# A change to a kernel

A Trainium2 kernel in raw Bass. Each change is traced through the code before it is run; then its result is given, and at the end why.

## The inputs

From the reference program:

~~~python
kernel_name = 'mk_perceiver_d1_seqx_r2_0a805f'
~~~

The reference program's inputs, by name, type and shape:

~~~text
x: float32 [64, 32, 512]
ctx_768: float32 [64, 257, 384]
L0_xattn_w_q: float32 [512, 1024]
L0_xattn_w_k: float32 [384, 1024]
L0_xattn_w_v: float32 [384, 1024]
L0_xattn_w_o: float32 [1024, 512]
L0_xattn_b_o: float32 [512]
L0_attn_w_attn: float32 [512, 1536]
L0_attn_w_proj: float32 [512, 512]
L0_attn_decay_raw: float32 [16]
L0_ffn_w1: float32 [512, 2048]
L0_ffn_b1: float32 [2048]
L0_ffn_w2: float32 [2048, 512]
L0_ffn_b2: float32 [512]
~~~

## The kernel

This version passes the check below. Parts that the changes do not touch are left out, as marked.

~~~python
from contextlib import ExitStack
import concourse.bass as bass
from concourse import mybir
F32 = mybir.dt.float32
F32R = mybir.dt.float32r
F16 = mybir.dt.float16
BF16 = mybir.dt.bfloat16
ALU = mybir.AluOpType
ACT = mybir.ActivationFunctionType
AX = mybir.AxisListType.X
P = 128
BANK = 512
QUAD = 32
HI, LO = 0, 1
# ... lines 15 to 17 left out
B, T, C = 64, 32, 512
S, CC = 257, 384
HX, DX = 16, 64
HS, DS = 16, 32
F = 2048
ROWS = B * T
INNER = HX * DX
DMA = 16
class Room:
# ... lines 27 to 32 left out
    def sb(self, name, shape, dt=F32, side=None):
        return self.stack.enter_context(self.nc.sbuf_tensor(f"{self.name}_{name}", shape, dt, side=side))
# ... lines 35 to 40 left out
    def sems(self, *names):
        made = [self.nc.alloc_semaphore(name=f"{self.name}_{n}") for n in names]
        self.used += made
        return made
    def sem_ring(self, name, n):
        return self.sems(*[f"{name}{i}" for i in range(n)])
def f32(ap):
    return ap.bitcast(F32)
# ... lines 49 to 55 left out
def make_identity(e, ident, ready):
    e.memset(ident[:], 0.0).then_inc(ready, 1)
# ... lines 58 to 61 left out
class Scaled:
    def __init__(self, room, ident, ident_ready, banks, moments, z=(), parts=None, side=None, first=()):
        self.ident, self.ident_ready, self.banks, self.moments = ident, ident_ready, banks, moments
        self.first = first
        tiles = moments.shape[1]
        self.parts = parts or [(0, tiles)]
# ... lines 68 to 70 left out
        self.steps, self.rooted, self.chain, self.turned, self.hi, self.lo = room.sems(
# ... lines 72 to 86 left out
    def guard(self, e, j=0):
        at = self.part(j)
        e.tensor_scalar(self.safe[:, at], self.moments[:, at, 1], EPS, None, ALU.add).then_inc(self.steps, 1)
    def finish(self, e, j=0):
        at, n = self.part(j), 7 * j
        safe, inv, corr = self.safe[:, at], self.inv[:, at], self.corr[:, at]
        e.wait_ge(self.rooted, j + 1)
        e.reciprocal(inv, self.std[:, at]).then_inc(self.steps, 1)
        e.wait_ge(self.steps, n + 2)
        e.tensor_tensor(corr, inv, inv, ALU.mult).then_inc(self.steps, 1)
        e.wait_ge(self.steps, n + 3)
        e.tensor_tensor(corr, corr, safe, ALU.mult).then_inc(self.steps, 1)
        e.wait_ge(self.steps, n + 4)
        e.tensor_scalar(corr, corr, -0.5, 1.5, ALU.mult, ALU.add).then_inc(self.steps, 1)
        e.tensor_scalar(self.minus[:, at], self.moments[:, at, 0], -1.0, None, ALU.mult).then_inc(self.steps, 1)
        e.wait_ge(self.steps, n + 5)
        e.tensor_tensor(inv, inv, corr, ALU.mult).then_inc(self.steps, 1)
    def prepare(self, e, j=0):
        self.guard(e, j)
        self.finish(e, j)
    def root(self, e, j=0):
        e.wait_ge(self.steps, 7 * j + 1)
        e.activation(self.std[:, self.part(j)], self.safe[:, self.part(j)], ACT.Sqrt).then_inc(self.rooted, 1)
    def scale(self, e, i, x):
        for j, (first, _) in enumerate(self.parts):
            if i == first:
                e.wait_ge(self.steps, 7 * (j + 1))
        if not self.place and i >= max(len(self.z), len(self.first)):
            e.wait_ge(self.turned, i - len(self.z) + 1)
        e.tensor_scalar(self.home(i), x, self.minus[:, i:i + 1], self.inv[:, i:i + 1],
                        ALU.add, ALU.mult).then_inc(self.chain, 1)
    def turn(self, e, i):
        bank, z = self.bank(i), self.home(i)
        if i == 0:
            e.wait_ge(self.ident_ready, 2)
        e.wait_ge(self.chain, i + 1)
# ... lines 123 to 127 left out
    def high(self, e, i, zt, row):
        bank = self.bank(i).rearrange("p (k r) -> p k r", k=C // P)
        e.wait_ge(self.turned, i + 1)
        e.activation(zt[:, HI, :, row:row + P], bank, ACT.Copy).then_inc(self.hi, 1)
    def low(self, e, i, zt, row):
        bank = self.bank(i).rearrange("p (k r) -> p k r", k=C // P)
        e.wait_ge(self.hi, i + 1)
        e.tensor_tensor(zt[:, LO, :, row:row + P], bank, f32(zt[:, HI, :, row:row + P]),
                        ALU.subtract).then_inc(self.lo, 1)
class FirstRows:
    def __init__(self, nc, stack, ident, ident_ready, moments):
        room = stack.enter_context(Room(nc, "p4a"))
        self.group, self.early = 256, 4
        self.zts = room.ring("zt", 2, [P, 2, C // P, self.group], F32R)
        self.xs = room.ring("x", 3, [P, C])
        self.x_in = room.sem_ring("x_in", 3)
        self.norm = Scaled(room, ident, ident_ready, [], moments, z=[room.sb("z", [P, C])[:]],
                           parts=[(0, self.early), (self.early, ROWS // P)])
# ... lines 146 to 148 left out
class FirstProducts:
    def __init__(self, nc, stack, ident, ident_ready, moments):
        room = stack.enter_context(Room(nc, "p5a"))
# ... lines 152 to 154 left out
        self.norm = Scaled(room, ident, ident_ready, [], moments, parts=[(0, self.early), (self.early, ROWS // P)],
                           side="right")
        self.w_in, = room.sems("w_in")
        self.late_in = room.sem_ring("late_in", 3)
def cross_attention(nc, kept, stack, ident, ident_ready, x_rows, w_q, w_k, w_v, w_o, b_o, ctx_dram, q_dram, o_dram,
                    x1_dram, moments, w_attn, w_proj, w_1, w_2, ffn_dram):
    G = 512
    NR, NQ, KT, NM = G // P, ROWS // G, C // P, INNER // P
    GB = 8
    GR = GB * T
    KC = CC // P
    SP = S // P
# ... lines 167 to 173 left out
    KO, NX = INNER // P, GR // P
    EARLY = 6
    with Room(nc, "p2") as room:
        def carve(within, name, shape, dt=F32):
            return within.enter_context(nc.sbuf_tensor(f"p2_{name}", shape, dt))
        with ExitStack() as first:
            wq = carve(first, "wq", [P, 2, KT, INNER], F32R)
            zts = [carve(first, f"zt{i}", [P, 2, KT, G], F32R) for i in range(2)]
            xs = [carve(first, f"x{i}", [P, C])[:] for i in range(4)]
            raw = [carve(first, f"raw{i}", [P, INNER])[:] for i in range(3)]
            wkr = carve(first, "wk_raw", [P, KC, INNER])
        with ExitStack() as second:
            qo = carve(second, "qo", [P, 2, KC, GB, HX, T], F32R)
        wattn = carve(kept, "wattn", [P, 2, KT, 3 * C], F32R)
        wproj = carve(stack, "wproj", [P, 2, KT, C], F32R)
        ahead = FirstRows(nc, stack, ident, ident_ready, moments)
        third = room.stack
# ... lines 191 to 196 stand in the diff
            quad = carve(second, "quad", [P, 2, 2, GR], F32R)
            ctx_in = [carve(second, f"ctx_in{i}", [P, SP, CC]) for i in range(2)]
            odd_in = carve(second, "odd_in", [P, CC])
            ctx = [carve(second, f"ctx{i}", [P, 2, SP, CC], F32R) for i in range(2)]
            ctxt = [carve(second, f"ctxt{i}", [P, 2, KC, KEYS], F32R) for i in range(2)]
            probt = [carve(second, "probt0", [P, 2, SP, ROW], F32R)]
            with ExitStack() as boundaries:
                carve(boundaries, "others", [P, 3 * ROW])
                o_first = carve(boundaries, "o_out", [P, 2, GR])
            probt.append(carve(second, "probt1", [P, 2, SP, ROW], F32R))
        w_raw = [carve(third, f"w_raw{i}", [P, C]) for i in range(4)]
        wo_late = carve(third, "wo_late", [P, 2, KO - EARLY, C], F32R)
        o_early, o_late = (carve(third, f"o_in{i}", [P, KO, GR]) for i in range(2))
        os_early, bias = carve(third, "o0", [P, 2, KO, GR], F32R), carve(third, "bias", [P, C])
        carve(third, "rest", [P, 384])
        with ExitStack() as second:
            wv = carve(second, "wv", [P, KC, HX, 2, DX], F32R)
        os_late = carve(third, "o1", [P, 2, KO, GR], F32R)
        carve(third, "rest_of_wv", [P, 2048])
# ... lines 216 to 254 left out
        def turned_behind(b):
            return [b + 2] if b % GB == GB - 1 and b + 2 < B else []
        b_out = [*b_mix, b_score[2]]
        b_x1 = [edge_bank(NG, j) for j in range(3)]
# ... lines 259 to 265 stand in the diff
        x_in, raw_in, q_out = (room.sem_ring(n, k) for n, k in (("x_in", 4), ("raw_in", 3), ("q_out", 3)))
        x_seen, wk_in, wq_hi, wq_pool, wq_dve, wv_hi, wv_lo = room.sems(
            "x_seen", "wk_in", "wq_hi", "wq_pool", "wq_dve", "wv_hi", "wv_lo")
        wk_turned, wk_hi, wk_lo = room.sems("wk_turned", "wk_hi", "wk_lo")
        projected, copied, lowered = room.sems("projected", "copied", "lowered")
        none_set, odds_got, odds_turned, odds_out = room.sems("none_set", "odds_got", "odds_turned", "odds_out")
        ctx_got, q_got, o_gone = (room.sem_ring(n, k) for n, k in (("ctx_got", 2), ("q_got", NQB), ("o_gone", 2)))
        blocks_got, = room.sems("blocks_got")
# ... lines 274 to 281 left out
        w_in, o_got, x1_got, x1_gone = (room.sem_ring(n, k) for n, k in (
# ... lines 283 to 287 left out
        for g in range(NG + 1):
            uses, order = [], []
            for kind, t in (("o", 0), ("o", 1), ("q", 0), ("q", 1), ("o", 2), ("q", 2), ("o", 3), ("q", 3)):
                if kind == "o" and g > 0:
                    order.append((kind, t, len(uses)))
# ... lines 293 to 313 left out
        def before_boundary(e, g, j):
            if j >= NE:
                bank_is_free(e, boundary[g][j - NE])
            elif j < 2 and g == 0:
                e.wait_ge(norm.lo, NQ * NR)
            elif j == 2 and g == 0:
                e.wait_ge(lowered, NQ * NM)
# ... lines 321 to 328 left out
            elif g == 0:
                e.wait_ge(lowered, NQ * NM - 4 + j - MIX + 1)
# ... lines 331 to 370 left out
        def high_block(e, k):
            e.wait_ge(w_in[buffer(k)], DMA * pieces(k))
            e.activation(blocks[k][1][:, HI], w_raw[buffer(k)][:], ACT.Copy).then_inc(w_hi, 1)
        def low_block(e, k):
            e.wait_ge(w_hi, k + 1)
            e.tensor_tensor(blocks[k][1][:, LO], w_raw[buffer(k)][:], f32(blocks[k][1][:, HI]),
                            ALU.subtract).then_inc(w_lo, 1)
# ... lines 378 to 385 left out
        def high_out(e, g, i):
# ... lines 387 to 391 left out
            e.activation(os_[g % 2][:, HI, two, :], o_in[g % 2][:, two, :], ACT.Copy).then_inc(os_hi, 1)
        def low_out(e, g, i, done):
            e.wait_ge(os_hi, KO // 2 * g + i + 1)
            two = slice(2 * i, 2 * i + 2)
            e.tensor_tensor(os_[g % 2][:, LO, two, :], o_in[g % 2][:, two, :], f32(os_[g % 2][:, HI, two, :]),
                            ALU.subtract).then_inc(done, 1)
        def weights_are_split(e, k):
            if k == 2:
                e.wait_ge(wq_dve, 1)
            else:
                e.wait_ge(wq_pool, (1, 2, 0, 3)[k])
        def scaled_at(g, m):
            return [(g + 1) * NR + m - 2] if g + 1 < NQ and 0 <= m - 2 < NR else []
        def turned_at(g, m):
            if g == 0:
                return [NR + 2 * (m - 4), NR + 2 * (m - 4) + 1] if m in (4, 5) else []
            return [(g + 1) * NR + m - 3] if g + 1 < NQ and 0 <= m - 3 < NR else []
        def sync(e):
            def load_x(i):
                if i >= 4:
# ... lines 412 to 420 stand in the diff
                e.dma_start(q_dram[HI, rows, cols], f32(q_hi[n % 3])).then_inc(q_out[n % 3], DMA)
                e.wait_ge(lowered, n + 1)
                e.dma_start(q_dram[LO, rows, cols], f32(q_lo[n % 3])).then_inc(q_out[n % 3], DMA)
            def load_blocks(b):
# ... lines 425 to 439 left out
            def load_queries(g, t):
                tile, cols = quads[t % NQB], slice(g * GR, (g + 1) * GR)
                if t == 0:
                    for i in range(3):
                        e.wait_ge(q_out[i], 2 * DMA * len(range(i, (g * GR // G + 1) * NM, 3)))
# ... lines 445 to 459 left out
            def store_ffn_block(j):
# ... lines 461 to 463 left out
                e.dma_start(ffn_dram[j, LO], w_raw[0][:]).then_inc(ffn_out, DMA)
            def store_values(g, t):
                e.wait_ge(o_whole, 2 * (g * NT + t + 1))
                e.dma_start(o_dram[2 * t * P:2 * (t + 1) * P, g * GR:(g + 1) * GR].rearrange(
# ... lines 468 to 478 stand in the diff
            e.dma_start(ctx_in[1][0:B, 0, :], ctx_dram[:, KEYS, :]).then_inc(odds_got, DMA)
            for k in range(KC):
                e.dma_start(ctx_in[1][0:B, 1, k * P:(k + 1) * P].rearrange("b (q c) -> b q c", q=NQD),
                            ctx_dram[:, KEYS, :].rearrange("b (q j c) -> j b q c", j=KC, c=QUAD)[k]).then_inc(
                                odds_got, DMA)
            for g in range(NQ):
                if g == 1:
                    for k in range(KC):
                        weights_are_split(e, k + 3 if k + 3 < KT else k)
                        e.dma_start(raw[k], w_v[k * P:(k + 1) * P, :]).then_inc(raw_in[k], DMA)
                for m in range(NM):
                    if g == NQ - 1 and m == FIRST_TWO[1][1] - 1:
                        load_blocks(1)
                    store_query(g * NM + m, g, m)
                    if m == NM - 2 and g + 2 < NQ:
# ... lines 494 to 548 left out
            for g in range(NG):
# ... lines 550 to 553 left out
                for n in range(g * NX, (g + 1) * NX):
# ... lines 555 to 558 left out
                    if n in loaded_at:
                        i = loaded_at[n]
                        e.wait_ge(x1_gone[i % 3], DMA * (i // 3 + 1))
                        if i >= 3:
                            e.wait_ge(ahead.norm.chain, i - 2)
                        e.dma_start(ahead.xs[i % 3][:], x1_dram[i * P:(i + 1) * P, :]).then_inc(ahead.x_in[i % 3], DMA)
        def gpsimd(e):
            def scale_rows(i):
                e.wait_ge(x_in[i % 4], DMA * (i // 4 + 1))
# ... lines 568 to 574 stand in the diff
                whole = plain[t % 2].rearrange("p (h b t) -> p h b t", h=2, b=GB)
                e.wait_ge(qo_hi, n * UNITS + ASIDE + 1)
                e.tensor_copy(hi, whole).then_inc(qo_mid, 1)
                e.wait_ge(qo_mid, n + 1)
                e.tensor_tensor(lo, whole, f32(hi), ALU.subtract).then_inc(qo_pool, 1)
            def low_value_weights(k):
                e.wait_ge(wv_hi, k + 1)
                e.tensor_tensor(wv[:, k, :, LO, :], raw[k].rearrange("p (h d) -> p h d", d=DX),
                                f32(wv[:, k, :, HI, :]), ALU.subtract).then_inc(wv_lo, 1)
            def shift(b):
                e.wait_ge(ctx_got[b % 2], DMA * (b // 2 + 1))
                e.wait_ge(odd_got, DMA * (b + 1))
                e.tensor_tensor(ctx_in[b % 2][:], ctx_in[b % 2][:], odd_in[:, None, :].to_broadcast(
                    [P, SP, CC]), ALU.subtract).then_inc(shifted, 1)
            def low_context(b):
                e.wait_ge(ctx_hi, b + 1)
                e.tensor_tensor(ctx[b % 2][:, LO], ctx_in[b % 2][:], f32(ctx[b % 2][:, HI]),
                                ALU.subtract).then_inc(ctx_lo, 1)
            def scale(b, tile):
                n = b * NT + tile
                e.wait_ge(inverted, n + 1)
                e.tensor_scalar(probs[n % 6][:, 0:KEYS], probs[n % 6][:, 0:KEYS], small[n % 4][:, 2:3], 1.0,
                                ALU.mult, ALU.mult).then_inc(normal, 1)
            def split_ffn_block(j):
                e.wait_ge(ffn_in, DMA * (j + 1))
                e.tensor_copy(w_raw[1][:].bitcast(F32R), w_raw[0][:]).then_inc(ffn_hi, 1)
                e.wait_ge(ffn_hi, j + 1)
# ... lines 602 to 607 stand in the diff
            for g in range(NQ):
                for m in range(NM):
                    for i in scaled_at(g, m):
                        scale_rows(i)
# ... lines 612 to 616 left out
            for b in range(B):
# ... lines 618 to 621 left out
                for tile in range(NT):
                    if tile == 2 and 0 < b % GB < GB - 1:
                        shift(b + 1)
                    scale(b, tile)
# ... lines 626 to 633 left out
            for n in range(NG * NX):
                e.wait_ge(x1_got[n % 3], DMA * (n // 3 + 1))
                e.tensor_tensor(x1s[n % 3][:], x1s[n % 3][:], bias[:], ALU.add).then_inc(biased, 1)
                if n in scaled_at_tile:
                    i = scaled_at_tile[n]
                    e.wait_ge(ahead.x_in[i % 3], DMA * (i // 3 + 1))
                    ahead.norm.scale(e, i, ahead.xs[i % 3][:])
        def tensor(e):
            def project(g, m):
                n, zt = g * NM + m, zts[g % 2]
                if n >= 4:
                    e.wait_ge(lowered, n - 3)
                accumulate(e, b_out[n % 4], [t for k in range(KT) for t in three(
                    lambda h, k=k: wq[:, h, k, m * P:(m + 1) * P],
                    lambda h, k=k: zt[:, h, k, :])]).then_inc(projected, 1)
            def project_first():
                for k in range(KT):
                    weights_are_split(e, k)
                    for m in range(4):
                        for n, (a, b) in enumerate(((HI, HI), (HI, LO), (LO, HI))):
                            made = e.matmul(b_out[m], wq[:, a, k, m * P:(m + 1) * P], zts[0][:, b, k, :],
# ... lines 655 to 660 stand in the diff
                if pair >= 2:
                    e.wait_ge(wk_lo, pair - 1)
                for k in range(KC):
                    made = e.transpose(b_wk[pair % 2][:, k * P:(k + 1) * P],
                                       wkr[:, k, pair * P:(pair + 1) * P], ident[:])
                made.then_inc(wk_turned, 1)
            def turn_odds():
                e.wait_ge(odds_got, (1 + KC) * DMA)
                e.wait_ge(wk_lo, NM)
                for s in range(2):
                    for k in range(KC):
                        made = e.transpose(b_turn[:, (s * KC + k) * B:(s * KC + k + 1) * B],
                                           ctx_in[1][0:B, s, k * P:(k + 1) * P], ident[0:B, 0:B])
# ... lines 674 to 719 left out
            def add_values(g, t, i, side, ks, bank):
                h, cols = 4 * t + 2 * i + side, slice(side * GR, (side + 1) * GR)
                for k in ks:
                    if h == 0:
                        e.wait_ge(out_lo, KC * (g * GB + GB - 1) + k + 1)
                    both, high = wv[:, k, h, :, :].rearrange("p s d -> p (s d)"), wv[:, k, h, HI, :]
# ... lines 726 to 749 left out
            def project_queries(g, t, j):
# ... lines 751 to 753 left out
                for m in range(KC):
# ... lines 755 to 758 left out
                    for i in range(2):
                        part = slice(i * GR, (i + 1) * GR)
                        for n, (a, b) in enumerate(((HI, HI), (HI, LO), (LO, HI))):
                            first = e.matmul(even[:, part], wk[top, a, 2 * t + i, cols], tile[top, b, i, :],
                                             start=n == 0, stop=n == 2)
                            second = e.matmul(odds[:, part], wk[low, a, 2 * t + i, cols], tile[low, b, i, :],
# ... lines 765 to 772 stand in the diff
                if g > 0:
                    e.wait_ge(norm.lo, NR * (g + 1))
                for m in range(4 if g == 0 else 0, NM):
                    project(g, m)
# ... lines 777 to 782 left out
            for g in range(NG + 1):
# ... lines 784 to 790 left out
                for b in range(g * GB, (g + 1) * GB):
                    first, second, last = b == g * GB, b == g * GB + 1, b == (g + 1) * GB - 1
                    scores(b, 0)
                    if second:
# ... lines 795 to 814 left out
            for g in range(NG):
                outs_are_split(e, g)
                for n in range(g * NX, (g + 1) * NX):
# ... lines 818 to 824 left out
                        lambda h, k=k: wo(k)[:, h, :])]).then_inc(put, 1)
                    if n in turned_at_tile:
                        if turned_at_tile[n] == 0:
                            after_boundary(e, NG, TURN)
                        ahead.norm.turn(e, turned_at_tile[n])
# ... lines 830 to 836 stand in the diff
                             ACT.Copy).then_inc(wv_hi, 1)
            def high_turned(b, part):
                if part == 0 and b == 0:
                    e.wait_ge(odds_out, 2)
                if part == 0 and b >= 2:
                    e.wait_ge(scored, NT * (b - 1))
# ... lines 843 to 846 left out
            def high_context(b):
                if b >= 2:
                    e.wait_ge(mixed, KC * (b - 1))
                if b == 0:
                    for i in range(3):
                        e.wait_ge(q_out[i], 2 * DMA * len(range(i, NQ * NM, 3)))
                e.wait_ge(shifted, b + 1)
                e.activation(ctx[b % 2][:, HI], ctx_in[b % 2][:], ACT.Copy).then_inc(ctx_hi, 1)
# ... lines 855 to 865 left out
            def high_probs(b, half):
# ... lines 867 to 871 left out
                e.activation(probt[b % 2][:, HI, :, half * 2 * P:(half + 1) * 2 * P],
                             probs_bank(b, half).rearrange("p (s r) -> p s r", s=SP), ACT.Copy).then_inc(probt_hi, 1)
# ... lines 874 to 877 left out
            def half_value(g, t, j):
# ... lines 879 to 881 left out
                for i, (low, high) in enumerate(((0, DX), (DX, 0))):
                    e.wait_ge(valued, 2 * n + i + 1)
                    e.activation(o_out[t % 2][low:low + DX, :, :].rearrange("p h r -> p (h r)"),
                                 edge_bank(g + 1, j + i)[high:high + DX, :], ACT.Copy).then_inc(o_half, 1)
            def high_query(g, t, j):
                if g > 0:
                    e.wait_ge(valued, ((g - 1) * NT + t + 1) * 2)
                for u in range(UNITS):
# ... lines 890 to 892 left out
                    if on_pool(n):
                        if g * NT + t >= 2:
                            e.wait_ge(qo_pool, g * NT + t - 1)
                        e.activation(plain[t % 2], bank, ACT.Copy).then_inc(qo_hi, 1)
                    else:
                        e.activation(
# ... lines 899 to 912 stand in the diff
                    if g == 0:
                        for i in turned_at(g, m):
                            norm.high(e, i, zts[1], i % NR * P)
                    e.wait_ge(projected, n + 1)
                    if n >= 3:
# ... lines 918 to 924 stand in the diff
                    if g == 1 and m >= NM - KC:
                        high_value_weights(m - (NM - KC))
                    if g == 1:
                        e.wait_ge(wk_turned, m + 1)
                        e.activation(wk[:, HI, m, :], b_wk[m % 2][:, 0:CC], ACT.Copy, scale=SCALE).then_inc(wk_hi, 1)
                    if g == 2 and m == 1:
                        e.wait_ge(odds_turned, 1)
                        e.activation(odd[:].rearrange("p k b -> p (k b)"), b_turn[:, 0:KC * B],
                                     ACT.Copy).then_inc(odds_out, 1)
                        e.activation(odd_minus[:].rearrange("p k b -> p (k b)"), b_turn[:, KC * B:2 * KC * B],
                                     ACT.Copy, scale=-1.0).then_inc(odds_out, 1)
                    for b, at in FIRST_TWO if g == NQ - 1 else ():
# ... lines 937 to 941 left out
            for g in range(NG + 1):
# ... lines 943 to 954 left out
                for b in range(g * GB, (g + 1) * GB):
                    first, second, last = b == g * GB, b == g * GB + 1, b == (g + 1) * GB - 1
# ... lines 957 to 988 left out
            for g in range(NG):
# ... lines 990 to 994 left out
                if g == 2:
                    ahead.norm.root(e, 0)
                for n in range(g * NX, (g + 1) * NX):
                    if n in turned_at_tile:
                        ahead.norm.high(e, turned_at_tile[n], *ahead.place(turned_at_tile[n]))
        def vector(e):
            def stats(i):
                e.wait_ge(x_in[i % 4], DMA * (i // 4 + 1))
                e.bn_stats(x_stats[i % 2][:], xs[i % 4]).then_inc(x_seen, 1)
                e.wait_ge(x_seen, 2 * i + 1)
# ... lines 1005 to 1011 stand in the diff
                        e.wait_ge(odds_out, 2)
                    elif k == 0 and b % GB == 2:
                        after_boundary(e, b // GB, TURN)
# ... lines 1015 to 1020 left out
            def low_turned(b, part):
                e.wait_ge(ctxt_hi, KC * b + part + 2)
                for k in (0, 1) if part == 0 else (2,):
                    e.scalar_tensor_tensor(
                        out=ctxt[b % 2][:, LO, k, :], in0=b_turn[:, (k % 2) * KEYS:(k % 2 + 1) * KEYS],
                        scalar=odd_minus[:, k, b:b + 1], in1=f32(ctxt[b % 2][:, HI, k, :]), op0=ALU.add,
                        op1=ALU.subtract).then_inc(ctxt_lo, 1)
# ... lines 1028 to 1038 left out
            def low_probs(b, half):
# ... lines 1040 to 1042 left out
                hi, lo = (probt[b % 2][:, s, :, half * 2 * P:(half + 1) * 2 * P] for s in (HI, LO))
                e.tensor_tensor(lo, probs_bank(b, half).rearrange("p (s r) -> p s r", s=SP), f32(hi),
                                ALU.subtract).then_inc(probt_lo, 1)
            def low_mix(b, m):
                e.wait_ge(out_hi, KC * b + m + 1)
                hi, lo = (qo[:, s, m, b % GB, :, :].rearrange("p h t -> p (h t)") for s in (HI, LO))
                e.scalar_tensor_tensor(out=lo, in0=b_mix[m], scalar=odd[:, m, b:b + 1], in1=f32(hi),
                                       op0=ALU.add, op1=ALU.subtract).then_inc(out_lo, 1)
# ... lines 1051 to 1056 left out
            def low_query(g, t, j):
                for u in range(UNITS):
                    n, m, side = (g * NT + t) * UNITS + u, u // 2, u % 2
                    if on_pool(n):
                        continue
                    e.wait_ge(qo_hi, n + 1)
                    hi, lo = (qo[:, s, m, :, 4 * t + side:4 * t + side + 3:2, :].rearrange(
                        "p b h t -> p h b t") for s in (HI, LO))
# ... lines 1065 to 1075 stand in the diff
            low_query_weights(2)
# ... lines 1077 to 1083 stand in the diff
                    if g == 0:
                        for i in turned_at(g, m):
                            norm.low(e, i, zts[1], i % NR * P)
                    if 0 < g < NQ - 1 and m < 2:
                        for i in ((g + 1) * NR + 2 * m, (g + 1) * NR + 2 * m + 1):
# ... lines 1089 to 1099 stand in the diff
                    if g == 1:
                        e.wait_ge(wk_hi, m + 1)
                        e.scalar_tensor_tensor(out=wk[:, LO, m, :], in0=b_wk[m % 2][:, 0:CC], scalar=SCALE,
                                               in1=f32(wk[:, HI, m, :]), op0=ALU.mult,
                                               op1=ALU.subtract).then_inc(wk_lo, 1)
                    for b, at in FIRST_TWO if g == NQ - 1 else ():
# ... lines 1106 to 1110 left out
            for g in range(NG + 1):
# ... lines 1112 to 1123 left out
                for b in range(g * GB, (g + 1) * GB):
                    first, second, last = b == g * GB, b == g * GB + 1, b == (g + 1) * GB - 1
# ... lines 1126 to 1198 left out
def self_attention(nc, ahead, after, x1_dram, x1_gone, wattn, wproj, decay_raw, ffn_dram, x2_dram, x2_moments, ended):
    G = ahead.group
    NR, NT, KT = G // P, ROWS // P, C // P
    NB = P // T
    HG = P // DS
    NM = HS // HG
    SCALE = 1.0 / float(DS) ** 0.5
    parts = [slice(j * QUAD, (j + 1) * QUAD) for j in range(NB)]
    with Room(nc, "p4") as room:
        zts, xs, x_in, norm = ahead.zts, ahead.xs, ahead.x_in, ahead.norm
# ... lines 1209 to 1223 left out
        norm.banks = after.norm.banks = room.banks("turn", 1)
        after.norm.z = norm.z
        mm = room.banks("mm", 3)
        blocks = room.stack.enter_context(nc.psum_tensor("p4_bank_blocks", [P, NB, NM, HG, T], F32))
        y_in, y_out = (room.sem_ring(n, 3) for n in ("y_in", "y_out"))
# ... lines 1229 to 1254 left out
        def sync(e):
            def load_x(i):
                e.wait_ge(norm.chain, min(i - 2, NT))
                if i - 2 > NT:
                    e.wait_ge(after.norm.chain, i - 2 - NT)
# ... lines 1260 to 1264 left out
                e.dma_start(xs[i % 3][:], source).then_inc(x_in[i % 3], DMA)
# ... lines 1266 to 1294 left out
        def gpsimd(e):
            def scale_rows(i):
                e.wait_ge(x_in[i % 3], DMA * (i // 3 + 1))
# ... lines 1298 to 1303 left out
            def low_mix(t):
                i = t % 2
                e.wait_ge(y_hi, t + 1)
                e.tensor_tensor(yt[i][:, LO], y_raw[i][:].rearrange("p m j q -> p m (j q)"),
                                f32(yt[i][:, HI]), ALU.subtract).then_inc(y_lo, 1)
# ... lines 1309 to 1314 left out
            for t in range(NT + 1):
                if t < NT:
# ... lines 1317 to 1319 left out
                    e.tensor_tensor(s, s, st[:, 0, :, None].to_broadcast([P, HS, T]),
                                    ALU.subtract).then_inc(less, 1)
# ... lines 1322 to 1326 left out
                if t < NT:
                    e.wait_ge(p_hi, t + 1)
                    e.tensor_tensor(pt[t % 2][:, LO], flat[t % 2][:], f32(pt[t % 2][:, HI]),
                                    ALU.subtract).then_inc(p_lo, 1)
# ... lines 1331 to 1421 left out
        def scalar(e):
# ... lines 1423 to 1428 left out
            def high_slice(kind, s, tiles, seen, done):
# ... lines 1430 to 1433 left out
                e.activation(tiles[s // 2 % 2][:, HI, half, :].rearrange("p m r -> p (m r)"),
                             bank_of(kind, s), ACT.Copy).then_inc(done, 1)
            def high_values(n):
# ... lines 1437 to 1439 left out
                e.activation(vs[n % 4][:, HI, :], bank_of("v", n), ACT.Copy).then_inc(v_hi, 1)
            def high_mix(t):
# ... lines 1442 to 1445 left out
                e.activation(yt[i][:, HI], y_raw[i][:].rearrange("p m j q -> p m (j q)"),
                             ACT.Copy).then_inc(y_hi, 1)
# ... lines 1448 to 1462 left out
            for t in range(NT + 1):
# ... lines 1464 to 1474 left out
                if t:
# ... lines 1476 to 1479 left out
                    for h, part in enumerate(parts):
                        e.activation(y_raw[i][part].rearrange("p m j q -> p j m q"),
                                     blocks[part, :, :, h, :], ACT.Copy).then_inc(y_cut, 1)
                if t == NT - 2:
                    high_mix(t - 1)
                if t < NT:
# ... lines 1486 to 1488 left out
                    e.activation(pt[t % 2][:, HI], flat[t % 2][:], ACT.Copy).then_inc(p_hi, 1)
# ... lines 1490 to 1493 left out
        def vector(e):
            def low_slice(kind, s, tiles, seen, done):
# ... lines 1496 to 1498 left out
                e.tensor_tensor(lo, bank_of(kind, s), f32(hi), ALU.subtract).then_inc(done, 1)
            def low_values(n):
                e.wait_ge(v_hi, n + 1)
                e.tensor_tensor(vs[n % 4][:, LO, :], bank_of("v", n), f32(vs[n % 4][:, HI, :]),
                                ALU.subtract).then_inc(v_lo, 1)
# ... lines 1504 to 1525 left out
            e.scalar_tensor_tensor(out=tmp2[:], in0=dec[:], scalar=0.0, in1=tmp[:], op0=ALU.min,
                                   op1=ALU.subtract).then_inc(made, 1)
# ... lines 1528 to 1592 left out
def feed_forward(nc, ahead, w1, x2_gone, x2_dram, b_1, ffn_dram, b_2, out_rows):
    G = 512
    NR, NG = G // P, ROWS // G
    KT, KF = C // P, F // P
# ... lines 1597 to 1602 left out
    WIDE = 4
    NT = NG * KF
    with Room(nc, "p5") as room:
        norm = ahead.norm
# ... lines 1607 to 1612 left out
        xs = room.ring("x", 4, [P, C])
        zts = [ahead.zt, room.sb("zt", [P, 2, KT, G], F32R)]
# ... lines 1615 to 1623 left out
        w_in, x_in, y_gone = (room.sem_ring(n, k) for n, k in (("w_in", WIDE), ("x_in", 4), ("y_gone", 4)))
# ... lines 1625 to 1646 left out
        def x_is_in(e, kind, i):
            at = x_at[kind, i]
            e.wait_ge(x_in[at % len(xs)], DMA * (at // len(xs) + 1))
        norm.banks, norm.place = room.banks("turn", 1), lambda i: x_of("z", i)
        def sync(e):
            def load_block(k):
                if k >= WIDE:
                    e.wait_ge(w_in[k % WIDE], DMA * (k // WIDE))
                e.dma_start(f32(w2[:, :, k, :]), ffn_dram[F // C * KT + k].rearrange("s p c -> p s c")).then_inc(
                    w_in[k % WIDE], DMA)
            def load_x(n):
# ... lines 1658 to 1664 left out
                e.dma_start(x_of(kind, i), x2_dram[i * P:(i + 1) * P, :]).then_inc(x_in[n % len(xs)], DMA)
# ... lines 1666 to 1690 left out
        def gpsimd(e):
# ... lines 1692 to 1696 left out
            for n in range(NT):
                a, w, g0 = (x[n % SETS] for x in (a_, w_, g0_))
                e.wait_ge(gelu1, n + 1)
                e.tensor_tensor(a[:], a[:], g0[:], ALU.subtract).then_inc(sloped, 1)
# ... lines 1701 to 1703 left out
        def tensor(e):
            def up(n):
# ... lines 1706 to 1709 left out
                if n == 0:
                    e.wait_ge(ahead.w_in, KT * DMA)
                if g == 0 and f > 0 and f % KT == 0:
                    e.wait_ge(ahead.late_in[f // KT - 1], KT * DMA)
# ... lines 1714 to 1737 left out
        def scalar(e):
# ... lines 1739 to 1744 left out
            for n in range(NT + LAG):
# ... lines 1746 to 1750 left out
                if n < NT:
# ... lines 1752 to 1756 left out
                    e.activation(w[:], a[:], ACT.Relu, bias=last[:], scale=-1.0).then_inc(left, 1)
# ... lines 1758 to 1766 left out
        def vector(e):
# ... lines 1768 to 1770 left out
            def rest_of(n):
                w, v = w_[n % SETS], v_[n % SETS]
                e.wait_ge(snapped, n + 1)
                e.scalar_tensor_tensor(out=w[:], in0=v[:], scalar=SNAP, in1=w[:], op0=ALU.subtract,
                                       op1=ALU.subtract).then_inc(apart, 1)
# ... lines 1776 to 1782 left out
            def output(i):
                e.wait_ge(y_round, i + 1)
                x_is_in(e, "y", i)
                e.scalar_tensor_tensor(out=x_of("y", i), in0=sums[i % 2][:], scalar=MAGIC, in1=x_of("y", i),
                                       op0=ALU.subtract, op1=ALU.add).then_inc(y_done, 1)
            norm.prepare(e, 1)
            e.wait_ge(b1_in, DMA)
            for n in range(NT + LAG):
# ... lines 1791 to 1795 left out
                if 0 <= n - 2 < NT:
                    k = n - 2
                    e.wait_ge(h_hi, k + 1)
                    e.scalar_tensor_tensor(out=ht[k % SETS][:, LO, :], in0=m_[k % SETS][:], scalar=MAGIC,
                                           in1=f32(ht[k % SETS][:, HI, :]), op0=ALU.subtract,
                                           op1=ALU.subtract).then_inc(h_lo, 1)
# ... lines 1802 to 1833 left out
def build(nc, x, ctx_768, L0_xattn_w_q, L0_xattn_w_k, L0_xattn_w_v, L0_xattn_w_o, L0_xattn_b_o,
# ... lines 1835 to 1843 left out
    with ExitStack() as kept:
        x1_moments, x2_moments = (kept.enter_context(nc.sbuf_tensor(
            n, [P, ROWS // P, 2], F32)) for n in ("x1_moments", "x2_moments"))
        ident = kept.enter_context(nc.sbuf_tensor("ident", [P, P], F32))
        ident_ready = nc.alloc_semaphore(name="ident_ready")
# ... lines 1849 to 1860 left out
def kernel(**inputs):
# ... lines 1862 to 1867 left out
    for name in _INS:
        a = _np.ascontiguousarray(inputs[name])
        arrays[f"in_{name}_dram"] = a
        args.append(nc.dram_tensor(f"in_{name}_dram", a.shape, _mybir.dt.from_np(a.dtype), kind="ExternalInput").ap())
    for i, (shape, dtype) in enumerate(_OUTS):
        dt = _mybir.dt.from_np(_np.dtype(dtype))
        args.append(nc.dram_tensor(f"out_{i}_dram", shape, dt, kind="ExternalOutput").ap())
# ... lines 1875 to 1878 left out
~~~

## The check

Each version is built for the chip and then run in the instruction-level simulator with its race detector on. The run must end, and the outputs must be finite and agree with the reference within bounds. A version can fail by a data race, a semaphore race, a deadlock, NaN or inf, wrong values, a read of memory that it has not written, or a refusal by the build. The simulator fills memory that was never written with NaN and refuses most reads of bytes that still belong to an earlier tile. The race detector takes semaphore waits and drains, with what follows from them, as order. Queue order serves between TensorE's matmuls and transposes, except in the row-tile case below; on another engine it does not order a compute instruction's write after an earlier compute instruction's read, whatever the distance. It also counts as data races, when nothing orders them, two engines on one PSUM bank and 32-partition quadrant, reads included; two matmuls from different row tiles of one tiling mode into one bank and quadrant; and two Pool instructions in which different Q7 cores both read or both write the same 16 partitions, the cores being counted from each operand's start partition. A wait on an engine's compute instruction covers its earlier compute instructions. Most reads of SBUF or PSUM bytes last written under another tensor's name are refused, padding included.

## Change 1, to the kernel above

~~~diff
--- before.py
+++ after.py
@@ -191,6 +191,8 @@
         x1s = [carve(third, f"x1_{i}", [P, C]) for i in range(3)]
         carve(third, "gap", [P, 432])
         with ExitStack() as second:
+            raw.append(carve(second, "raw3", [P, INNER])[:])
+        with ExitStack() as second:
             wk = carve(second, "wk", [P, 2, NM, CC], F32R)
         wo_early = carve(third, "wo_early", [P, 2, EARLY, C], F32R)
         with ExitStack() as second:
@@ -259,7 +261,7 @@
         b_wk = [b_probt, b_turn]
         ready, = room.sems("exp_ready")
         norm = Scaled(room, ident, ident_ready, b_score[0:2], x_moments, z=z,
-                      parts=[(g * NR, (g + 1) * NR) for g in range(NQ)],
+                      parts=[(0, NR // 2), (NR // 2, NR), *((g * NR, (g + 1) * NR) for g in range(1, NQ))],
                       first=[(b_score[0], z[0]), (b_score[1], z[1]), (b_probt, z[2]),
                              (b_turn, blocks_in[:].rearrange("p i k c -> p (i k c)")[:, 0:C])])
         ahead.norm.banks = [b_turn]
@@ -412,9 +414,7 @@
                     e.wait_ge(norm.chain, i - 3)
                 e.dma_start(xs[i % 4], x_rows[i * P:(i + 1) * P, :]).then_inc(x_in[i % 4], DMA)
             def load_query_weights(k):
-                if k >= 3:
-                    e.wait_ge(wq_pool, k - 2)
-                e.dma_start(raw[k % 3], w_q[k * P:(k + 1) * P, :]).then_inc(raw_in[k % 3], DMA)
+                e.dma_start(raw[k], w_q[k * P:(k + 1) * P, :]).then_inc(raw_in[k % 3], DMA)
             def store_query(n, g, m):
                 rows, cols = slice(m * P, (m + 1) * P), slice(g * G, (g + 1) * G)
                 e.wait_ge(copied, n + 1)
@@ -468,11 +468,10 @@
                     "(s p) r -> p s r", p=P), o_out[t % 2]).then_inc(o_gone[t % 2], DMA)
             for i in range(NR):
                 load_x(i)
-            for k in range(KT - 1):
+            for k in range(KT):
                 load_query_weights(k)
             for i in range(NR, 2 * NR):
                 load_x(i)
-            load_query_weights(KT - 1)
             for q in range(NQD):
                 e.dma_start(wkr[q * QUAD:(q + 1) * QUAD], w_k[q * KC * QUAD:(q + 1) * KC * QUAD, :].rearrange(
                     "(j c) n -> c j n", c=QUAD)).then_inc(wk_in, DMA)
@@ -568,7 +567,7 @@
                 norm.scale(e, i, xs[i % 4])
             def low_query_weights(k):
                 e.wait_ge(wq_hi, k + 1)
-                e.tensor_tensor(wq[:, LO, k, :], raw[k % 3], f32(wq[:, HI, k, :]), ALU.subtract).then_inc(wq_pool, 1)
+                e.tensor_tensor(wq[:, LO, k, :], raw[k], f32(wq[:, HI, k, :]), ALU.subtract).then_inc(wq_pool, 1)
             def split_query(g, t):
                 n = g * NT + t
                 hi, lo = (qo[:, s, 1, :, 4 * t:4 * t + 3:2, :].rearrange("p b h t -> p h b t") for s in (HI, LO))
@@ -602,6 +601,8 @@
                 e.tensor_tensor(w_raw[0][:].bitcast(F32R), w_raw[0][:], w_raw[1][:], ALU.subtract).then_inc(ffn_lo, 1)
             make_identity(e, ident, ident_ready)
             e.memset(f32(none[:]), 0.0).then_inc(none_set, 1)
+            for i in range(NR // 2):
+                norm.scale(e, i, xs[i])
             e.wait_ge(norm.chain, NR)
             for k in (0, 1, 3):
                 low_query_weights(k)
@@ -655,6 +656,10 @@
                                             start=k == 0 and n == 0, stop=k == KT - 1 and n == 2)
                         if k == KT - 1:
                             made.then_inc(projected, 1)
+            def keep_busy(n):
+                e.wait_ge(ident_ready, 2)
+                for _ in range(n):
+                    e.transpose(b_out[0][:, 0:P], ident[:], ident[:])
             def turn_weights(pair):
                 if pair == 0:
                     e.wait_ge(wk_in, NQD * DMA)
@@ -765,8 +770,10 @@
                                               start=n == 0, stop=n == 2)
                     first.then_inc(queried, 1)
                     second.then_inc(queried, 1)
+            keep_busy(40)
             for i in range(NR):
                 norm.turn(e, i)
+            keep_busy(12)
             e.wait_ge(norm.lo, NR)
             project_first()
             for g in range(NQ):
@@ -830,7 +837,7 @@
         def scalar(e):
             def high_query_weights(k):
                 e.wait_ge(raw_in[k % 3], DMA * (k // 3 + 1))
-                e.activation(wq[:, HI, k, :], raw[k % 3], ACT.Copy).then_inc(wq_hi, 1)
+                e.activation(wq[:, HI, k, :], raw[k], ACT.Copy).then_inc(wq_hi, 1)
             def high_value_weights(k):
                 e.wait_ge(raw_in[k], DMA * (len(range(k, KT, 3)) + 1))
                 e.activation(wv[:, k, :, HI, :], raw[k].rearrange("p (h d) -> p h d", d=DX),
@@ -899,14 +906,17 @@
                             qo[:, HI, m, :, 4 * t + side:4 * t + side + 3:2, :].rearrange(
                                 "p b h t -> p h b t"),
                             bank.rearrange("p (h b t) -> p h b t", h=2, b=GB), ACT.Copy).then_inc(qo_hi, 1)
-            norm.root(e)
-            for k in range(2):
-                high_query_weights(k)
-            for i in range(NR):
+            norm.root(e, 0)
+            norm.root(e, 1)
+            high_query_weights(0)
+            for i in range(NR // 2):
+                norm.high(e, i, zts[0], i * P)
+            high_query_weights(1)
+            for i in range(NR // 2, NR):
                 norm.high(e, i, zts[0], i * P)
             for k in range(2, KT):
                 high_query_weights(k)
-            norm.root(e, 1)
+            norm.root(e, 2)
             for g in range(NQ):
                 for m in range(NM):
                     n = g * NM + m
@@ -918,7 +928,7 @@
                         e.wait_ge(q_out[n % 3], 2 * DMA * (n // 3))
                     e.activation(q_hi[n % 3], b_out[n % 4], ACT.Copy).then_inc(copied, 1)
                     if g > 0 and g + 1 < NQ and m == 1:
-                        norm.root(e, g + 1)
+                        norm.root(e, g + 2)
                     if g > 0:
                         for i in turned_at(g, m):
                             norm.high(e, i, zts[(g + 1) % 2], i % NR * P)
@@ -1005,7 +1015,7 @@
                 e.bn_aggr(x_moments[:, i, :], x_stats[i % 2][:]).then_inc(x_seen, 1)
             def low_query_weights(k):
                 e.wait_ge(wq_hi, k + 1)
-                e.tensor_tensor(wq[:, LO, k, :], raw[k % 3], f32(wq[:, HI, k, :]), ALU.subtract).then_inc(wq_dve, 1)
+                e.tensor_tensor(wq[:, LO, k, :], raw[k], f32(wq[:, HI, k, :]), ALU.subtract).then_inc(wq_dve, 1)
             def turn_context(b, part):
                 for k in (0, 1) if part == 0 else (2,):
                     if b == 0 and k == 0:
@@ -1065,11 +1075,13 @@
                     e.tensor_tensor(
                         lo, edge_bank(g, j + u).rearrange("p (h b t) -> p h b t", h=2, b=GB),
                         f32(hi), ALU.subtract).then_inc(qo_lo, 1)
-            for i in range(NR):
-                stats(i)
-            e.wait_ge(x_seen, 2 * NR)
-            norm.prepare(e)
-            for i in range(NR):
+            for j in range(2):
+                for i in range(j * NR // 2, (j + 1) * NR // 2):
+                    stats(i)
+                e.wait_ge(x_seen, NR * (j + 1))
+                norm.prepare(e, j)
+            e.wait_ge(norm.chain, NR // 2)
+            for i in range(NR // 2, NR):
                 norm.scale(e, i, xs[i])
             for i in range(NR):
                 norm.low(e, i, zts[0], i * P)
@@ -1077,7 +1089,7 @@
             for i in range(NR, 2 * NR):
                 stats(i)
             e.wait_ge(x_seen, 2 * NR * 2)
-            norm.prepare(e, 1)
+            norm.prepare(e, 2)
             for g in range(NQ):
                 for m in range(NM):
                     n = g * NM + m
@@ -1089,11 +1101,11 @@
                             stats(i)
                     if 0 < g < NQ - 1 and m == 1:
                         e.wait_ge(x_seen, 2 * NR * (g + 2))
-                        norm.guard(e, g + 1)
+                        norm.guard(e, g + 2)
                     e.wait_ge(copied, n + 1)
                     e.tensor_tensor(q_lo[n % 3], b_out[n % 4], f32(q_hi[n % 3]), ALU.subtract).then_inc(lowered, 1)
                     if 0 < g < NQ - 1 and m == 1:
-                        norm.finish(e, g + 1)
+                        norm.finish(e, g + 2)
                     if g > 0:
                         for i in turned_at(g, m):
                             norm.low(e, i, zts[(g + 1) % 2], i % NR * P)
~~~

### Trace

1. The hunks, in order.
 - `raw3` `[P, INNER]` is carved where `wk` will be and appended to `raw`.
 - `norm` parts become (0,2), (2,4), then (4,8) and so on.
 - `load_query_weights(k)` loses `e.wait_ge(wq_pool, k - 2)` and writes `raw[k]`; its semaphore stays `raw_in[k % 3]`.
 - Sync issues all four weight loads before x tiles 4 to 7.
 - Pool's low split reads `raw[k]`, and Pool scales tiles 0 and 1.
 - TensorE gets `keep_busy(40)` and `keep_busy(12)` into `b_out[0][:, 0:P]`.
 - ScalarE's high split reads `raw[k]`; roots 0 and 1 run first, the highs are interleaved, and later roots shift by one.
 - VectorE's low split reads `raw[k]`; stats and prepare run in two halves, VectorE scales tiles 2 and 3, and later part indices shift by one.

2. Space under `raw3`. The `first` stack takes wq 32768, zts 32768, xs 8192, raw 12288 and wkr 12288, which is 98304 bytes. The third layout takes wattn 49152, wproj 16384, zt 16384, x 6144, z 2048, x1s 6144 and gap 1728, which is 97984. Five 64-byte Scaled arrays would bring that to 98304, although their lines are left out. So `raw3` fills the first 4096 bytes of `wk` and appears to start past `first`. `wk` is 24576 bytes, so no peak grows.

3. Is `raw3` still being read when `wk` is written? ScalarE first writes `wk[:, HI, 0]` at g = 1. `raw3` is read by ScalarE's high(3) and Pool's low(3). `project_first` calls `weights_are_split(e, 3)`, which waits for `wq_pool` 3, the third of Pool's k = 0, 1, 3. ScalarE waits on `projected` before g = 1. TensorE's increments of `projected` follow that Pool wait, so the reuse is ordered. For high(3) itself, Pool's low(3) waited for `wq_hi` 4, which covers it. The `w_v` loads use only `raw[0..2]`, behind `weights_are_split`.

4. `norm` counts. Part 0 raises `steps` to 7 and part 1 to 14. VectorE waits for `x_seen` 4 after two tiles and 8 after four, at two increments per tile. `prepare(e, 2)` is for tiles 4 to 7, and `finish` starts there from n = 14. ScalarE's root(0) waits for 1, root(1) for 8 and root(2) for 15. At g = 1 the index g + 2 = 3 is tiles 8 to 11; at g = 2 it is 4, tiles 12 to 15, the last of the five parts. These counts agree.

5. Two engines now increment `norm.chain` for the first four tiles. Pool scales tiles 0 and 1 after `steps` 7, giving 1 and 2. VectorE has `e.wait_ge(norm.chain, NR // 2)` before tiles 2 and 3, giving 3 and 4. Pool then waits for 4 before going on. No value can be met by the wrong increment. Pool's read of `xs[0]` has no `x_in` wait of its own, but `steps` 7 follows VectorE's stats, which waited for `x_in`. The reload of `xs[0]` as tile 4 waits for chain 1, after Pool's read.

6. Could the new order block? Pool makes the identity, then scales tiles 0 and 1 once part 0 is prepared. That needs root(0) on ScalarE, which comes first there. VectorE's part 1 needs root(1), next on ScalarE, which needs only the guard at `steps` 8. High(0) needs turned(0), which needs chain 1, so ScalarE's order runs through. TensorE's filler needs `ident_ready` 2, from Pool's first instructions. Sync's load of tile 4 waits for chain 1, with all weight loads already issued. No cycle appears.

7. `keep_busy`. An fp32 transpose of the identity into a PSUM bank is legal. Only TensorE touches `b_out[0]` until `copied`, and `project_first` opens with `start=k == 0 and n == 0`, overwriting the filler. The norm turns use `b_score`, `b_probt` and `b_turn`, as far as the printed `first=` list shows. The filler writes full-array output, so queue order suffices between it and the matmuls.

8. Weight-load semaphores. The issue now is k = 0, 1, 2, 3 back to back:
 - k = 0 increments `raw_in[0]` by 16
 - k = 1 increments `raw_in[1]`
 - k = 2 increments `raw_in[2]`
 - k = 3 increments `raw_in[0]` by 16

 ScalarE waits with `e.wait_ge(raw_in[k % 3], DMA * (k // 3 + 1))`: 16 for k = 0 and 32 for k = 3. Can load 3 help fill the 16 meant for load 0? Before the change, load 3 waited for `wq_pool` 1. That follows Pool's low(0), which follows `wq_hi` 1, which follows ScalarE's wait for 16, so load 3 could not start earlier. That wait is deleted.

9. Does another wait stand in for it? The loop `for i in range(NR): load_x(i)` has i below 4 and skips the `chain` wait. Nothing stands between the four weight loads on Sync, and the separate buffer `raw3` protects only the bytes. The Trainium skill, in "DMA: Bandwidth & Descriptors", says that DMAs complete out of issue order and that two in flight on one semaphore can satisfy the first's count before its data has all landed. So `raw_in[0]` may reach 16 with, for example, 10 increments of load 0 and 6 of load 3, while part of `raw[0]` is unwritten.

10. Consequences. ScalarE's high(0) may read `raw[0]` under its DMA, a possible unordered or unwritten read. More directly, the wait for 16 can be met by increments of two unordered DMAs, whatever timing a run has. The waits for 32 and for `w_v`'s 48 are full totals: the k = 0 `w_v` load follows `weights_are_split(e, 3)`, so they stay sound.

11. Forecast. Layout, `norm` counts, the filler and the engine order close. The fault is the shared `raw_in[0]` under loads 0 and 3 with an intermediate wait at 16. It is present on every schedule as a semaphore ambiguity, while stale data is only possible on some. The semaphore race is expected first.

Verdict before the run: it fails with a semaphore race (chance of passing: 6 in 100).

### Result

The version failed with a semaphore race.

~~~text
SemaphoreRace: Activation (I-8406) waits for semaphore $121 p2_raw_in0 >= 16, which can be met by SP (I-16109) (incremented it to 16) and also by SP (I-16112) (incremented it to 32): on hardware the wait may pass after either.
~~~

## Trying a fix

Steps 8 and 9 found it: SP's I-16109 is load 0, raising p2_raw_in0 to 16, and I-16112 is load 3, raising it to 32. ScalarE's wait for 16 is I-8406. Making Sync wait for 16 before load 3 supplies the order without changing any count.

~~~diff
--- before.py
+++ after.py
@@ -415,4 +415,6 @@
                 e.dma_start(xs[i % 4], x_rows[i * P:(i + 1) * P, :]).then_inc(x_in[i % 4], DMA)
             def load_query_weights(k):
+                if k >= 3:
+                    e.wait_ge(raw_in[k % 3], DMA * (k // 3))
                 e.dma_start(raw[k], w_q[k * P:(k + 1) * P, :]).then_inc(raw_in[k % 3], DMA)
             def store_query(n, g, m):
~~~

Load 3 is now issued only after all 16 increments of load 0, so no increment of it can help fill ScalarE's 16. Load 0 waits for nothing new, so Sync cannot block there. The totals 32 and 48, the buffers and the space stay as they were. The remaining risk is a second fault hidden by the first, in the split of norm between Pool and VectorE or in the reuse of raw3's bytes; the printed orders of both close. Chance of passing: 86 in 100.

The patched version passed the check.

The pass confirms that ordering load 3 after load 0's full count removes the race, and the check finds no second fault behind it; the patched version was not run on a chip. The patch cures the fault. It gives up the overlap of loads 0 and 3, and holds every later load on Sync until load 0 has landed. A semaphore of its own for load 3, with the waits recounted, would be another place to mend.

## Why change 1 failed

A DMA's increment that can help fill a count awaited for another DMA must be ordered after that wait, or after the increments it counts. The Trainium skill ("DMA: Bandwidth & Descriptors") gives the reason: a later DMA's early engine completions can fill the count. Before the change, `e.wait_ge(wq_pool, k - 2)` gave load 3 that order.

On a chip. The fault could do harm (not run): the skill reports stale partitions read when two DMAs in flight share one semaphore.

The trace in hindsight. The forecast of a semaphore race was right. Step 8 decided it, by setting the 16 wanted for load 0 against load 3's increments and finding the deleted wait; step 9 showed that nothing on Sync replaces it. Step 2 rested on left-out lines for the small arrays of `Scaled`, and step 7 partly on unprinted bank definitions. The patched version keeps `raw3`, the two-part `norm`, the scaling shared by Pool and VectorE, and `keep_busy`, so the check accepts those together.

To carry over. When a change gives each DMA its own buffer and drops the wait that guarded buffer reuse, check whether that wait also kept a second DMA off a shared semaphore while an intermediate count was still awaited.
